# A change to a kernel

A Trainium2 kernel in raw Bass. Each change is traced through the code before it is run; then its result is given, and at the end why.

## The inputs

From the reference program:

~~~python
kernel_name = 'mk_dlrm_tower_d1_rec_r8_6db859'
~~~

The reference program's inputs, by name, type and shape:

~~~text
dense_ctx: float32 [1024, 16]
ids: int32 [1024, 24]
tbl_0: float32 [125000, 16]
tbl_1: float32 [1000, 16]
tbl_2: float32 [1000, 16]
tbl_3: float32 [1000, 16]
tbl_4: float32 [12500, 16]
tbl_5: float32 [12500, 16]
tbl_6: float32 [1250, 16]
tbl_7: float32 [1250, 16]
tbl_8: float32 [1250, 16]
tbl_9: float32 [125000, 16]
tbl_10: float32 [125000, 16]
tbl_11: float32 [12500, 16]
tbl_12: float32 [1250, 16]
tbl_13: float32 [12500, 16]
tbl_14: float32 [12500, 16]
tbl_15: float32 [1250, 16]
tbl_16: float32 [1250, 16]
tbl_17: float32 [1000, 16]
tbl_18: float32 [1250, 16]
tbl_19: float32 [125000, 16]
tbl_20: float32 [1000, 16]
tbl_21: float32 [12500, 16]
tbl_22: float32 [1250, 16]
tbl_23: float32 [125000, 16]
W_top1: float32 [208, 512]
b_top1: float32 [512]
W_top2: float32 [512, 256]
b_top2: float32 [256]
W_top3: float32 [256, 1]
L0_rec_W0: float32 [576, 64]
L0_rec_W1: float32 [1536, 64]
L0_rec_W2: float32 [1536, 64]
~~~

## The kernel

This version passes the check below.

~~~python
from contextlib import ExitStack
import concourse.bass as bass
from concourse import mybir
ALU = mybir.AluOpType
ACT = mybir.ActivationFunctionType
F32 = mybir.dt.float32
BF16 = mybir.dt.bfloat16
I32 = mybir.dt.int32
AX_X = mybir.AxisListType.X
B, F, D, H = 1024, 24, 16, 64
N_TABLES = F
DENSE = 16
TOP1, TOP2 = 512, 256
P = 128
NBLK = B // P
HS = P // 2
NU = 2 * NBLK
DH = D // 2
NT = DH * HS
FP = 2
NC = F // FP
GRP = 8
NG = HS // GRP
GC = F + 1
SHIFTS = [[1, 2, 3, 4, 5], [6, 7, 8, 9, 10], [11, 0, 12]]
ROWS0 = [F * len(s) for s in SHIFTS]
BOTH = [ROWS0[0], ROWS0[1], F]
R0 = ROWS0[0]
NPART = 3
FR = NPART * F
SEL1 = 0
SEL0 = SEL1 + NC * P
SELT = SEL0 + 4 * R0
IDENT = SELT + F
MASK = IDENT + P
N_CONST = MASK + GRP
ORDER = ["c0", "c1", "c2", "c3", "c4", "a", "c5", "b0", "c6", "b1", "c7", "b2", "c8", "c9", "c10", "c11"]
SPREAD = ["c1", "c3", "c5", "c7", "c9", "c11"]
LAST = [w for w in ORDER if w[0] == "c"]
HEAD = ["a", "b0", "b1", "b2"]
def numbers(order):
    return {w: n for n, w in enumerate(w for w in order if w != "a")}
def ring_numbers(order):
    return {w: n for n, w in enumerate(w for w in order if w not in SPREAD)}
NUMBER, RING = numbers(ORDER), ring_numbers(ORDER)
NZ = 3
def cin_tower(nc, t, out):
    with ExitStack() as ctx:
        def sb(name, shape, dt=F32):
            return ctx.enter_context(nc.sbuf_tensor(name, shape, dt))
        def sem(name):
            return ctx.enter_context(nc.semaphore(name))
        ids_sb = sb("ids_sb", [P, NBLK * F], I32)
        idx = sb("idx", [P, F], I32)
        emb = sb("emb", [P, F, D])
        consts = sb("consts", [P, N_CONST])
        sel = sb("sel", [P, MASK], BF16)
        parts = sb("parts", [P, D, NPART, F], BF16)
        rest = sb("rest", [P, F, D])
        xp = sb("xp", [FR, P, D], BF16)
        a0 = sb("a0", [P, 2, NT])
        x1 = sb("x1", [P, 2, 2, NT])
        ab = sb("ab", [P, len(SPREAD), 2, NT])
        prod = sb("prod", [P, NZ, 2, NT])
        x2 = sb("x2", [P, HS, D])
        x2t = sb("x2t", [P, NG, P])
        bd = sb("bd", [P, NG, 2, GRP, GC])
        gram = sb("gram", [P, NC + 1, 2, HS])
        z1h = sb("z1h", [P, 2, HS])
        z3b = sb("z3b", [H, 2, HS])
        za = sb("za", [P, 2, NBLK * HS])
        zb = sb("zb", [H + DENSE, 2, NBLK * HS])
        w0 = sb("w0", [P, 3, H])
        w0t = sb("w0t", [P, 3, H])
        w1 = sb("w1", [P, NC, H])
        w2 = sb("w2", [P, NC, H])
        wt1a = sb("wt1a", [P, TOP1])
        wt1b = sb("wt1b", [H + DENSE, TOP1])
        wt2 = sb("wt2", [P, TOP1 // P, TOP2])
        wt3 = sb("wt3", [P, TOP2 // P])
        bt1 = sb("bt1", [P, TOP1 // P])
        bt2 = sb("bt2", [P, TOP2 // P])
        dense = sb("dense", [P, NBLK, DENSE])
        h1 = sb("h1", [P, TOP1 // P, 2, NBLK * HS])
        h2 = sb("h2", [P, TOP2 // P, 2, NBLK * HS])
        y = sb("y", [1, P, NBLK])
        ps = ctx.enter_context(nc.psum_tensor("ps", [P, 8, 512], F32))
        X1B, X2B, M0, M1 = 4, 5, 6, 7
        ids_loaded = sem("ids_loaded")
        consts_loaded = sem("consts_loaded")
        cin_loaded = sem("cin_loaded")
        dense_loaded = sem("dense_loaded")
        top_loaded = sem("top_loaded")
        idx_ready = sem("idx_ready")
        gathered = sem("gathered")
        sel_ready = sem("sel_ready")
        w0_ready = sem("w0_ready")
        bd_ones = sem("bd_ones")
        high_split = sem("high_split")
        rest_ready = sem("rest_ready")
        mid_split = sem("mid_split")
        low_split = sem("low_split")
        xp_ready = sem("xp_ready")
        xp_copied = sem("xp_copied")
        filled = sem("filled")
        a0_copied = sem("a0_copied")
        x0_stored = sem("x0_stored")
        spread = {w: sem(f"spread_{w}") for w in SPREAD}
        multiplied = sem("multiplied")
        summed = sem("summed")
        x1_copied = sem("x1_copied")
        z1_reduced = sem("z1_reduced")
        z1_added = sem("z1_added")
        x2_copied = sem("x2_copied")
        x0t_ready = sem("x0t_ready")
        bd_built = sem("bd_built")
        x2t_ready = sem("x2t_ready")
        x2t_copied = sem("x2t_copied")
        gram_ready = sem("gram_ready")
        gram_copied = sem("gram_copied")
        z2_copied = sem("z2_copied")
        z3_ready = sem("z3_ready")
        z3b_copied = sem("z3b_copied")
        z3_added = sem("z3_added")
        dense_turned = sem("dense_turned")
        dense_copied = sem("dense_copied")
        h1_ready = sem("h1_ready")
        h1_copied = sem("h1_copied")
        h2_ready = sem("h2_ready")
        h2_copied = sem("h2_copied")
        y_ready = sem("y_ready")
        y_copied = sem("y_copied")
        stored = sem("stored")
        ident = consts[:, IDENT:IDENT + P]
        mask = consts[:, MASK:MASK + GRP]
        def fills_before(u):
            return len(HEAD) + len(RING) * u
        def products_before(u):
            return len(HEAD) - 1 + len(NUMBER) * u
        def slot(r):
            return 2 * (r % 2)
        block = ctx.enter_context(nc.Block())
        @block.sync
        def _(sp):
            sp.dma_start(ids_sb[:, :], t["ids"].rearrange("(s k) f -> s (k f)", k=NBLK)).then_inc(ids_loaded, 16)
            sp.dma_start(consts[:, :], t["consts"]).then_inc(consts_loaded, 16)
            for j, w in ((0, w0), (1, w0t)):
                sp.dma_start(w[0:R0, 0:2, :], t["W0_pairs"][j, 0:2 * R0, :].rearrange("(c r) o -> r c o", c=2)
                             ).then_inc(cin_loaded, 16)
                sp.dma_start(w[0:ROWS0[2], 2, :], t["W0_pairs"][j, 2 * R0:2 * R0 + ROWS0[2], :]
                             ).then_inc(cin_loaded, 16)
            sp.dma_start(w1[:, :, :], t["L0_rec_W1"].rearrange("(c r) o -> r c o", r=P)).then_inc(cin_loaded, 16)
            sp.dma_start(w2[:, :, :], t["L0_rec_W2"].rearrange("(c r) o -> r c o", r=P)).then_inc(cin_loaded, 16)
            sp.dma_start(dense[:, :, :], t["dense_ctx"].rearrange("(s k) c -> s k c", k=NBLK)).then_inc(dense_loaded, 16)
            for rows, src in ((slice(0, H), H), (slice(H, P), 0)):
                sp.dma_start(wt1a[rows, :], t["W_top1"][src:src + H, :]).then_inc(top_loaded, 16)
            sp.dma_start(wt1b[:, :], t["W_top1"][P:P + H + DENSE, :]).then_inc(top_loaded, 16)
            sp.dma_start(wt2[:, :, :], t["W_top2"].rearrange("(r c) m -> r c m", r=P)).then_inc(top_loaded, 16)
            sp.dma_start(wt3[:, :], t["W_top3"].rearrange("(r c) m -> r (c m)", r=P)).then_inc(top_loaded, 16)
            sp.dma_start(bt1[:, :], t["b_top1"].rearrange("(r c) -> r c", r=P)).then_inc(top_loaded, 16)
            sp.dma_start(bt2[:, :], t["b_top2"].rearrange("(r c) -> r c", r=P)).then_inc(top_loaded, 16)
            def spread_x0(u, par, first=False):
                sp.wait_ge(a0_copied, u + 1)
                sp.dma_start(t["x0d"][par, :, :], a0[0:F, :, :].rearrange("f p n -> f (p n)")).then_inc(x0_stored, 16)
                sp.wait_ge(x0_stored, 16 * u + 16)
                for j, w in enumerate(SPREAD):
                    if not first and j > 0:
                        sp.wait_ge(multiplied, products_before(u - 1) + NUMBER[w] + 1)
                    for f2 in range(FP):
                        f = FP * int(w[1:]) + f2
                        sp.dma_start(ab[H * f2:H * f2 + H, j, :, :].rearrange("h p n -> h (p n)"),
                                     t["x0d"][par, f:f + 1, :].to_broadcast([H, 2 * NT])).then_inc(spread[w], 16)
            spread_x0(0, 0, first=True)
            with sp.Fori(0, NBLK - 1) as i:
                spread_x0(2 * i + 1, 1)
                spread_x0(2 * i + 2, 0)
            spread_x0(NU - 1, 1)
            sp.wait_ge(y_copied, 2)
            sp.dma_start(out.rearrange("(a s) k -> a (s k)", a=1), y[:, :, :].rearrange("a s k -> a (s k)")
                         ).then_inc(stored, 16)
            sp.wait_ge(stored, 16)
        N_CIN, N_TOP = 6 * 16, 7 * 16
        @block.gpsimd
        def _(pool):
            def gather():
                for f in range(F):
                    pool.indirect_dma_start(emb[:, f, :], None, t[f"tbl_{f}"],
                                            bass.IndirectOffsetOnAxis(ap=idx[:, f:f + 1], axis=0)
                                            ).then_inc(gathered, 16)
            pool.wait_ge(ids_loaded, 16)
            pool.tensor_copy(idx[:, :], ids_sb[:, 0:F]).then_inc(idx_ready, 1)
            pool.wait_ge(idx_ready, 1)
            with pool.Fori(0, NBLK - 1) as k:
                gather()
                pool.wait_ge(low_split, k + 1)
                pool.tensor_copy(idx[:, :], ids_sb[:, bass.ds(k * F + F, F)]).then_inc(idx_ready, 1)
                pool.wait_ge(idx_ready, k + 2)
            gather()
        @block.scalar
        def _(act):
            def split_high(k):
                act.wait_ge(gathered, (k + 1) * (16 * F))
                act.wait_ge(xp_ready, 2 * k)
                nc.scalar.activation(parts[:, :, 0, :], emb[:, :, :].rearrange("s f d -> s d f"),
                                     ACT.Copy).then_inc(high_split, 1)
            def split_mid(k):
                act.wait_ge(rest_ready, k + 1)
                nc.scalar.activation(parts[:, :, 1, :], rest[:, :, :].rearrange("s f d -> s d f"),
                                     ACT.Copy).then_inc(mid_split, 1)
            def copy_xp(k, h):
                act.wait_ge(xp_ready, 2 * k + h + 1)
                nc.scalar.activation(xp[:, :, DH * h:DH * h + DH].rearrange("r s d -> r d s"),
                                     ps[0:FR, M1, :].bitcast(BF16).rearrange("r (d s) -> r d s", s=P),
                                     ACT.Copy).then_inc(xp_copied, 1)
            def copy_a0(u, n, r):
                act.wait_ge(filled, n + 1)
                s = slot(r)
                nc.scalar.activation(a0[0:R0, :, :], ps[0:R0, s:s + 2, :], ACT.Copy).then_inc(a0_copied, 1)
            def copy_x1(u, par, head=False):
                act.wait_ge(summed, products_before(u - 1) + NUMBER["b2"] + 1 if not head else 3)
                for twice in range(2):
                    for p in range(2):
                        ins = nc.scalar.activation(x1[HS * twice:HS * twice + H, par, p, :],
                                                   ps[HS * p:HS * p + H, X1B, :], ACT.Copy)
                ins.then_inc(x1_copied, 1)
            def copy_x2(u, h, last=False):
                act.wait_ge(summed, products_before(u) + (NC if last else len(NUMBER)))
                nc.scalar.activation(x2[:, :, DH * h:DH * h + DH], ps[:, X2B, :].rearrange("r (s d) -> r s d", d=DH),
                                     ACT.Copy).then_inc(x2_copied, 1)
            def build_bd(k):
                act.wait_ge(x0t_ready, k + 1)
                for j in range(GRP):
                    ins = nc.scalar.activation(bd[:, :, :, j, 0:F].rearrange("r g p f -> r (g p) f"),
                                               ps[:, M0, 0:NG * 2 * F].rearrange("r (a f) -> r a f", f=F),
                                               ACT.Copy, scale=mask[:, j:j + 1])
                ins.then_inc(bd_built, 1)
            def copy_x2t(k, j):
                act.wait_ge(x2t_ready, 2 * k + j + 1)
                nc.scalar.activation(x2t[:, 4 * j:4 * j + 4, :].rearrange("r g c -> r (g c)"), ps[:, M0 + j, :],
                                     ACT.Copy).then_inc(x2t_copied, 1)
            def copy_gram(k, j):
                act.wait_ge(gram_ready, 4 * k + j + 1)
                n = 2 * GRP
                for p in range(2):
                    g = ps[HS * p:HS * p + H, M0 + j % 2, 0:n * GC].rearrange("r (s f) -> r s f", f=GC)
                    for f2 in range(FP):
                        ins = nc.scalar.activation(
                            gram[H * f2:H * f2 + H, 0:NC + 1 - f2, p, n * j:n * j + n].rearrange("r f s -> r s f"),
                            g[:, :, f2:GC:FP], ACT.Copy)
                ins.then_inc(gram_copied, 1)
            def copy_z2(k):
                act.wait_ge(gram_copied, 4 * k + 4)
                nc.scalar.activation(za[0:H, :, bass.ds(k * HS, HS)], gram[0:H, NC, :, :], ACT.Copy
                                     ).then_inc(z2_copied, 1)
            def copy_z3b(k):
                act.wait_ge(z3_ready, k + 1)
                nc.scalar.activation(z3b[:, :, :].rearrange("o p s -> o (p s)"), ps[H:P, M0, 0:P], ACT.Copy
                                     ).then_inc(z3b_copied, 1)
            act.wait_ge(consts_loaded, 16)
            act.wait_ge(dense_turned, 1)
            for p in range(2):
                ins = nc.scalar.activation(
                    zb[H:H + DENSE, p, :].rearrange("c (k s) -> c k s", s=HS),
                    ps[0:DENSE, X1B:X1B + 2, :].rearrange("c b (k s) -> c (b k) s", s=P)[:, :, HS * p:HS * p + HS],
                    ACT.Copy)
            ins.then_inc(dense_copied, 1)
            split_high(0)
            split_mid(0)
            copy_xp(0, 0)
            copy_a0(0, 0, 0)
            copy_x1(0, 0, head=True)
            def odd_step(u, k, last=False):
                copy_x2(u - 1, 0)
                if not last:
                    split_high(k + 1)
                    split_mid(k + 1)
                    copy_xp(k + 1, 0)
                    copy_a0(u + 1, fills_before(u) + RING["a"], RING["a"])
                build_bd(k)
                if not last:
                    copy_x1(u + 1, 0)
            def even_step(u, k, first=False):
                if not first:
                    copy_x2(u - 1, 1)
                copy_xp(k, 1)
                if not first:
                    copy_x2t(k - 1, 0)
                    copy_x2t(k - 1, 1)
                copy_a0(u + 1, fills_before(u) + RING["a"], RING["a"])
                if not first:
                    for j in range(4):
                        copy_gram(k - 1, j)
                copy_x1(u + 1, 1)
                if not first:
                    copy_z2(k - 1)
                    copy_z3b(k - 1)
            even_step(0, 0, first=True)
            with act.Fori(0, NBLK - 1) as i:
                odd_step(2 * i + 1, i)
                even_step(2 * i + 2, i + 1)
            odd_step(NU - 1, NBLK - 1, last=True)
            copy_x2(NU - 1, 1, last=True)
            for j in range(2):
                copy_x2t(NBLK - 1, j)
            for j in range(4):
                copy_gram(NBLK - 1, j)
            copy_z2(NBLK - 1)
            copy_z3b(NBLK - 1)
            act.wait_ge(top_loaded, N_TOP)
            for m in range(TOP1 // P):
                act.wait_ge(h1_ready, m + 1)
                for p in range(2):
                    ins = nc.scalar.activation(h1[:, m, p, :], ps[:, 2 * m + p, :], ACT.Relu, bias=bt1[:, m:m + 1])
                ins.then_inc(h1_copied, 1)
            for m in range(TOP2 // P):
                act.wait_ge(h2_ready, m + 1)
                for p in range(2):
                    ins = nc.scalar.activation(h2[:, m, p, :], ps[:, 2 * m + p, :], ACT.Relu, bias=bt2[:, m:m + 1])
                ins.then_inc(h2_copied, 1)
            for p in range(2):
                act.wait_ge(y_ready, p + 1)
                nc.scalar.activation(y[:, HS * p:HS * p + HS, :],
                                     ps[0:1, 4 + p, :].rearrange("a (k s) -> a s k", k=NBLK),
                                     ACT.Copy).then_inc(y_copied, 1)
        @block.vector
        def _(dve):
            def split_rest(k):
                dve.wait_ge(high_split, k + 1)
                nc.vector.tensor_tensor(rest[:, :, :].rearrange("s f d -> s d f"),
                                        emb[:, :, :].rearrange("s f d -> s d f"), parts[:, :, 0, :],
                                        ALU.subtract).then_inc(rest_ready, 1)
            def split_low(k):
                dve.wait_ge(mid_split, k + 1)
                nc.vector.tensor_tensor(parts[:, :, 2, :], rest[:, :, :].rearrange("s f d -> s d f"),
                                        parts[:, :, 1, :], ALU.subtract).then_inc(low_split, 1)
            def multiply(what, u, par, n, r, fills, products):
                if what in SPREAD:
                    dve.wait_ge(spread[what], 32 * u + 32)
                    x0 = ab[:, SPREAD.index(what), :, :]
                else:
                    dve.wait_ge(filled, fills + r + 1)
                    x0 = ps[:, slot(r):slot(r) + 2, :]
                if not isinstance(products, int) or products + n >= NZ:
                    dve.wait_ge(summed, products + n - NZ + 1)
                rows = P if what[0] == "c" else ROWS0[int(what[1])]
                other = x1[0:rows, par, :, :] if what[0] == "c" else a0[0:rows, :, :]
                nc.vector.tensor_tensor(prod[0:rows, n % NZ, :, :], x0[0:rows], other, ALU.mult
                                        ).then_inc(multiplied, 1)
            def reduce_z1(u, h):
                dve.wait_ge(x1_copied, u + 1)
                nc.vector.tensor_reduce(z1h[:, h, :], ps[:, X1B, :].rearrange("r (s d) -> r s d", d=DH), AX_X, ALU.add
                                        ).then_inc(z1_reduced, 1)
            def add_z1(u, k):
                dve.wait_ge(z1_reduced, u + 1)
                for p in range(2):
                    rows = slice(HS * p, HS * p + H)
                    ins = nc.vector.tensor_tensor(za[H:P, p, bass.ds(k * HS, HS)], z1h[rows, 0, :], z1h[rows, 1, :],
                                                  ALU.add)
                ins.then_inc(z1_added, 1)
            def add_z3(k):
                dve.wait_ge(z3b_copied, k + 1)
                nc.vector.tensor_tensor(zb[0:H, :, bass.ds(k * HS, HS)],
                                        ps[0:H, M0, 0:P].rearrange("o (p s) -> o p s", p=2), z3b[:, :, :],
                                        ALU.add).then_inc(z3_added, 1)
            def step(u, k, par, first=False, last=False):
                order = LAST if last else ORDER
                number, ring = numbers(order), ring_numbers(order)
                for q, what in enumerate(order):
                    if what == "a":
                        continue
                    if what == "c0":
                        dve.wait_ge(x1_copied, u + 1)
                    if what == "b0":
                        dve.wait_ge(a0_copied, u + 2)
                    multiply(what, u, par, number[what], ring.get(what), fills_before(u), products_before(u))
                    if q == 0:
                        reduce_z1(u, par)
                    if q == 1 and par == 1 and not last:
                        split_rest(k + 1)
                    if q == 2 and par == 1 and not last:
                        split_low(k + 1)
                    if q == 3 and par == 1:
                        add_z1(u, k)
                if par == 0 and not first:
                    add_z3(k - 1)
            dve.wait_ge(consts_loaded, 16)
            nc.vector.tensor_copy(sel[:, :], consts[:, 0:MASK]).then_inc(sel_ready, 1)
            nc.vector.tensor_copy(bd[:, :, :, :, F].rearrange("r g p j -> r (g p) j"),
                                  mask.unsqueeze(1).to_broadcast([P, 2 * NG, GRP])).then_inc(bd_ones, 1)
            dve.wait_ge(cin_loaded, N_CIN)
            for c in range(3):
                ins = nc.vector.tensor_tensor(w0[0:BOTH[c], c, :], w0[0:BOTH[c], c, :], w0t[0:BOTH[c], c, :], ALU.add)
            ins.then_inc(w0_ready, 1)
            split_rest(0)
            split_low(0)
            dve.wait_ge(a0_copied, 1)
            for j in range(3):
                multiply(f"b{j}", 0, 0, j, 1 + j, 0, 0)
            step(0, 0, 0, first=True)
            with dve.Fori(0, NBLK - 1) as i:
                step(2 * i + 1, i, 1)
                step(2 * i + 2, i + 1, 0)
            step(NU - 1, NBLK - 1, 1, last=True)
            add_z3(NBLK - 1)
        @block.tensor
        def _(pe):
            def fill(what, r, h, free):
                s = slot(r)
                if free is not None:
                    pe.wait_ge(*free)
                if what[0] == "c":
                    col, m = SEL1 + int(what[1:]) * P, P
                else:
                    j = 0 if what == "a" else 1 + int(what[1])
                    col, m = SEL0 + j * R0, R0 if what == "a" else ROWS0[j - 1]
                for p in range(2):
                    ins = nc.tensor.matmul(ps[0:m, s + p, :], sel[0:FR, col:col + m],
                                           xp[:, HS * p:HS * p + HS, DH * h:DH * h + DH],
                                           start=True, stop=True)
                ins.then_inc(filled, 1)
            def contract(what, n):
                j = int(what[1:])
                if what[0] == "c":
                    rows, w, bank, end = P, w1[:, j, :], X2B, NC - 1
                else:
                    rows, w, bank, end = ROWS0[j], w0[0:ROWS0[j], j, :], X1B, 2
                for p in range(2):
                    ins = nc.tensor.matmul(ps[HS * p:HS * p + H, bank, :], w, prod[0:rows, n % NZ, p, :],
                                           start=j == 0, stop=j == end)
                ins.then_inc(summed, 1)
            def build_xp(k, h):
                turned = ps[0:FR, M1, :].bitcast(BF16)
                for d in range(DH):
                    ins = nc.tensor.transpose(turned[:, P * d:P * d + P],
                                              parts[:, DH * h + d, :, :].rearrange("s n f -> s (n f)"),
                                              sel[:, IDENT:IDENT + P])
                ins.then_inc(xp_ready, 1)
            def turn_x0(k):
                for g in range(NG):
                    for p in range(2):
                        c = F * (2 * g + p)
                        s = HS * p + GRP * g
                        ins = nc.tensor.matmul(ps[:, M0, c:c + F], xp[:, s:s + GRP, :].rearrange("r s d -> r (s d)"),
                                               sel[0:FR, SELT:SELT + F], start=True, stop=True)
                ins.then_inc(x0t_ready, 1)
            def turn_x2(k, j):
                for g in range(4):
                    gg = 4 * j + g
                    ins = nc.tensor.transpose(ps[:, M0 + j, P * g:P * g + P], x2[:, GRP * gg:GRP * gg + GRP, :].rearrange("r s d -> r (s d)"), ident)
                ins.then_inc(x2t_ready, 1)
            def grams(k, j):
                n = GRP * GC
                for g in range(2):
                    gg = 2 * j + g
                    for p in range(2):
                        ins = nc.tensor.matmul(ps[HS * p:HS * p + H, M0 + j % 2, n * g:n * g + n],
                                               x2t[:, gg, HS * p:HS * p + H],
                                               bd[:, gg, p, :, :].rearrange("r j f -> r (j f)"), start=True, stop=True)
                ins.then_inc(gram_ready, 1)
            def layer3(c0, c1):
                half = NC // 2
                for c in range(c0, c1):
                    for n in range(2):
                        ins = nc.tensor.matmul(ps[H * n:H * n + H, M0, 0:P], w2[:, c + half * n, :],
                                               gram[:, c + half * n, :, :].rearrange("r p s -> r (p s)"),
                                               start=c == 0, stop=c == half - 1)
                if c1 == half:
                    ins.then_inc(z3_ready, 1)
            def gram_extra(k, q, tail=False):
                if q == 3:
                    pe.wait_ge(x2_copied, 2 * k + 2)
                    pe.wait_ge(bd_built, k + 1)
                    turn_x2(k, 0)
                if q == 4:
                    if not tail:
                        pe.wait_ge(xp_copied, 2 * k + 4)
                    turn_x2(k, 1)
                if q == 6:
                    pe.wait_ge(x2t_copied, 2 * k + 1)
                    grams(k, 0)
                if q == 7:
                    pe.wait_ge(x2t_copied, 2 * k + 2)
                    grams(k, 1)
                if q == 9:
                    pe.wait_ge(gram_copied, 4 * k + 1)
                    grams(k, 2)
                if q == 11:
                    pe.wait_ge(gram_copied, 4 * k + 2)
                    grams(k, 3)
                if q == 13:
                    if tail:
                        pe.wait_ge(gram_copied, 4 * k + 4)
                    layer3(0, 3)
                if q == 14:
                    layer3(3, 6)
            def extra(k, par, q, first, last):
                if par == 0:
                    if q == 1:
                        pe.wait_ge(xp_copied, 2 * k + 1)
                        build_xp(k, 1)
                    if not first:
                        gram_extra(k - 1, q)
                else:
                    if q == 2:
                        pe.wait_ge(xp_copied, 2 * k + 2)
                        turn_x0(k)
                    if q == 4 and not last:
                        pe.wait_ge(low_split, k + 2)
                        build_xp(k + 1, 0)
            def step(u, k, par, first=False, last=False):
                order, before = LAST if last else ORDER, HEAD if first else ORDER
                number, ring = numbers(order), ring_numbers(order)
                back = {w: n - len(numbers(before)) for w, n in numbers(before).items()}
                ring_names = list(ring_numbers(before))[-2:] + list(ring)
                names = before[-2:] + order
                for q, what in enumerate(order):
                    if q == 13 and par == 0 and not first:
                        pe.wait_ge(gram_copied, 4 * k)
                    waited = None
                    if what in ring:
                        r = ring[what]
                        reader = ring_names[r]
                        if what == "a":
                            pe.wait_ge(xp_copied, 2 * k + 2 + par)
                        if reader == "a":
                            free = (a0_copied, u + 2)
                        else:
                            waited = back[reader] if r < 2 else number[reader]
                            free = (multiplied, products_before(u) + waited + 1)
                        fill(what, r, 1 - par if what[0] != "c" else par, free)
                    old = names[q]
                    if old != "a":
                        n = back[old] if q < 2 else number[old]
                        if n != waited:
                            pe.wait_ge(multiplied, products_before(u) + n + 1)
                        if old == "c0" and not first:
                            pe.wait_ge(x2_copied, u)
                        if old == "b0":
                            pe.wait_ge(z1_reduced, u + 1)
                        contract(old, n)
                    extra(k, par, q, first, last)
            pe.wait_ge(consts_loaded, 16)
            pe.wait_ge(dense_loaded, 16)
            for k in range(NBLK):
                ins = nc.tensor.transpose(ps[0:DENSE, X1B + k // 4, P * (k % 4):P * (k % 4) + P], dense[:, k, :], ident)
            ins.then_inc(dense_turned, 1)
            pe.wait_ge(sel_ready, 1)
            pe.wait_ge(low_split, 1)
            build_xp(0, 0)
            pe.wait_ge(xp_copied, 1)
            pe.wait_ge(w0_ready, 1)
            pe.wait_ge(cin_loaded, N_CIN)
            pe.wait_ge(bd_ones, 1)
            pe.wait_ge(dense_copied, 1)
            fill("a", 0, 0, None)
            fill("b0", 1, 0, None)
            fill("b1", 2, 0, (a0_copied, 1))
            fill("b2", 3, 0, (multiplied, 1))
            contract("b0", 0)
            step(0, 0, 0, first=True)
            with pe.Fori(0, NBLK - 1) as i:
                step(2 * i + 1, i, 1)
                step(2 * i + 2, i + 1, 0)
            step(NU - 1, NBLK - 1, 1, last=True)
            done = products_before(NU - 1) + NC
            for n in (NC - 2, NC - 1):
                pe.wait_ge(multiplied, done - NC + n + 1)
                contract(f"c{n}", n)
            for q in range(len(ORDER)):
                gram_extra(NBLK - 1, q, tail=True)
            pe.wait_ge(top_loaded, N_TOP)
            pe.wait_ge(z3_added, NBLK)
            pe.wait_ge(z2_copied, NBLK)
            pe.wait_ge(z1_added, NBLK)
            for m in range(TOP1 // P):
                cols = slice(m, TOP1, TOP1 // P)
                for w, x, start in ((wt1a, za, True), (wt1b, zb, False)):
                    for p in range(2):
                        ins = nc.tensor.matmul(ps[:, 2 * m + p, :], w[:, cols], x[:, p, :], start=start, stop=not start)
                ins.then_inc(h1_ready, 1)
            for m in range(TOP2 // P):
                for c in range(TOP1 // P):
                    pe.wait_ge(h1_copied, c + 1)
                    for p in range(2):
                        ins = nc.tensor.matmul(ps[:, 2 * m + p, :], wt2[:, c, m:TOP2:TOP2 // P], h1[:, c, p, :],
                                               start=c == 0, stop=c == TOP1 // P - 1)
                ins.then_inc(h2_ready, 1)
            for p in range(2):
                for c in range(TOP2 // P):
                    pe.wait_ge(h2_copied, c + 1)
                    ins = nc.tensor.matmul(ps[0:1, 4 + p, :], wt3[:, c:c + 1], h2[:, c, p, :],
                                           start=c == 0, stop=c == TOP2 // P - 1)
                ins.then_inc(y_ready, 1)
def selections():
    import numpy as np
    c = np.zeros((P, N_CONST), np.float32)
    for part in range(NPART):
        for f in range(F):
            row = F * part + f
            c[row, SEL1 + f * H:SEL1 + f * H + H] = 1
            for j in range(R0 // F):
                c[row, SEL0 + F * j + f] = 1
            for n, shifts in enumerate(SHIFTS):
                for j, shift in enumerate(shifts):
                    c[row, SEL0 + R0 * (1 + n) + F * j + (f - shift) % F] = 1
            c[row, SELT + f] = 1
    c[:, IDENT:IDENT + P] = np.eye(P)
    c[:, MASK:MASK + GRP] = np.repeat(np.eye(GRP), D, axis=0)
    return c
def pair_rows(w):
    import numpy as np
    w = w.reshape(F, F, H)
    f = np.concatenate([np.arange(F) for s in SHIFTS for _ in s])
    g = np.concatenate([(np.arange(F) + shift) % F for s in SHIFTS for shift in s])
    return np.stack([w[f, g], w[g, f]])
_INS = ["dense_ctx", "ids"] + [f"tbl_{i}" for i in range(N_TABLES)] + [
    "W_top1", "b_top1", "W_top2", "b_top2", "W_top3", "L0_rec_W1", "L0_rec_W2"]
def kernel(**inputs):
    import numpy as _np
    import concourse.bacc as _bacc
    from concourse import mybir as _mybir
    from concourse.bass_utils import run_bass_kernel_spmd as _run
    nc = _bacc.Bacc("TRN2", target_bir_lowering=False, num_devices=1)
    arrays = {name: _np.ascontiguousarray(inputs[name]) for name in _INS}
    arrays["W0_pairs"] = _np.ascontiguousarray(pair_rows(_np.asarray(inputs["L0_rec_W0"])))
    arrays["consts"] = selections()
    tensors = {
        name: nc.dram_tensor(f"in_{name}_dram", a.shape, _mybir.dt.from_np(a.dtype), kind="ExternalInput").ap()
        for name, a in arrays.items()
    }
    tensors["x0d"] = nc.dram_tensor("x0d", (2, F, 2 * NT), _mybir.dt.float32, kind="Internal").ap()
    out = nc.dram_tensor("out_0_dram", (B, 1), _mybir.dt.float32, kind="ExternalOutput").ap()
    cin_tower(nc, tensors, out)
    r = _run(nc, [{f"in_{name}_dram": a for name, a in arrays.items()}], core_ids=[0])
    return r.results[0]["out_0_dram"]
~~~

## The check

Each version is built for the chip and then run in the instruction-level simulator with its race detector on. The run must end, and the outputs must be finite and agree with the reference within bounds. A version can fail by a data race, a semaphore race, a deadlock, NaN or inf, wrong values, a read of memory that it has not written, or a refusal by the build. The simulator fills memory that was never written with NaN and refuses most reads of bytes that still belong to an earlier tile.

## Change 1, to the kernel above

~~~diff
--- before.py
+++ after.py
@@ -34,7 +34,7 @@
 IDENT = SELT + F
 MASK = IDENT + P
 N_CONST = MASK + GRP
-ORDER = ["c0", "c1", "c2", "c3", "c4", "a", "c5", "b0", "c6", "b1", "c7", "b2", "c8", "c9", "c10", "c11"]
+ORDER = ["c0", "c1", "c2", "c3", "c4", "c5", "a", "c6", "b0", "b1", "c7", "b2", "c8", "c9", "c10", "c11"]
 SPREAD = ["c1", "c3", "c5", "c7", "c9", "c11"]
 LAST = [w for w in ORDER if w[0] == "c"]
 HEAD = ["a", "b0", "b1", "b2"]
@@ -43,7 +43,8 @@
 def ring_numbers(order):
     return {w: n for n, w in enumerate(w for w in order if w not in SPREAD)}
 NUMBER, RING = numbers(ORDER), ring_numbers(ORDER)
-NZ = 3
+NZ = 5
+LAG = 3
 def cin_tower(nc, t, out):
     with ExitStack() as ctx:
         def sb(name, shape, dt=F32):
@@ -333,7 +334,7 @@
                 dve.wait_ge(mid_split, k + 1)
                 nc.vector.tensor_tensor(parts[:, :, 2, :], rest[:, :, :].rearrange("s f d -> s d f"),
                                         parts[:, :, 1, :], ALU.subtract).then_inc(low_split, 1)
-            def multiply(what, u, par, n, r, fills, products):
+            def multiply(what, u, par, n, r, fills, products, shift=0):
                 if what in SPREAD:
                     dve.wait_ge(spread[what], 32 * u + 32)
                     x0 = ab[:, SPREAD.index(what), :, :]
@@ -344,7 +345,7 @@
                     dve.wait_ge(summed, products + n - NZ + 1)
                 rows = P if what[0] == "c" else ROWS0[int(what[1])]
                 other = x1[0:rows, par, :, :] if what[0] == "c" else a0[0:rows, :, :]
-                nc.vector.tensor_tensor(prod[0:rows, n % NZ, :, :], x0[0:rows], other, ALU.mult
+                nc.vector.tensor_tensor(prod[0:rows, (n + shift) % NZ, :, :], x0[0:rows], other, ALU.mult
                                         ).then_inc(multiplied, 1)
             def reduce_z1(u, h):
                 dve.wait_ge(x1_copied, u + 1)
@@ -395,7 +396,7 @@
             split_low(0)
             dve.wait_ge(a0_copied, 1)
             for j in range(3):
-                multiply(f"b{j}", 0, 0, j, 1 + j, 0, 0)
+                multiply(f"b{j}", 0, 0, j, 1 + j, 0, 0, shift=NZ - 3)
             step(0, 0, 0, first=True)
             with dve.Fori(0, NBLK - 1) as i:
                 step(2 * i + 1, i, 1)
@@ -501,7 +502,7 @@
                     if not first:
                         gram_extra(k - 1, q)
                 else:
-                    if q == 2:
+                    if q == LAG:
                         pe.wait_ge(xp_copied, 2 * k + 2)
                         turn_x0(k)
                     if q == 4 and not last:
@@ -512,7 +513,7 @@
                 number, ring = numbers(order), ring_numbers(order)
                 back = {w: n - len(numbers(before)) for w, n in numbers(before).items()}
                 ring_names = list(ring_numbers(before))[-2:] + list(ring)
-                names = before[-2:] + order
+                names = before[-LAG:] + order
                 for q, what in enumerate(order):
                     if q == 13 and par == 0 and not first:
                         pe.wait_ge(gram_copied, 4 * k)
@@ -530,7 +531,7 @@
                         fill(what, r, 1 - par if what[0] != "c" else par, free)
                     old = names[q]
                     if old != "a":
-                        n = back[old] if q < 2 else number[old]
+                        n = back[old] if q < LAG else number[old]
                         if n != waited:
                             pe.wait_ge(multiplied, products_before(u) + n + 1)
                         if old == "c0" and not first:
@@ -556,14 +557,13 @@
             fill("b0", 1, 0, None)
             fill("b1", 2, 0, (a0_copied, 1))
             fill("b2", 3, 0, (multiplied, 1))
-            contract("b0", 0)
             step(0, 0, 0, first=True)
             with pe.Fori(0, NBLK - 1) as i:
                 step(2 * i + 1, i, 1)
                 step(2 * i + 2, i + 1, 0)
             step(NU - 1, NBLK - 1, 1, last=True)
             done = products_before(NU - 1) + NC
-            for n in (NC - 2, NC - 1):
+            for n in range(NC - LAG, NC):
                 pe.wait_ge(multiplied, done - NC + n + 1)
                 contract(f"c{n}", n)
             for q in range(len(ORDER)):
~~~

### Trace

1. The diff, hunk by hunk.
- `ORDER`: `a` moves from position 5 to 6, `b0` to 8 and `b1` to 9. This changes `NUMBER` and `RING`.
- `NZ` 3→5 (slots of `prod`); new constant `LAG = 3`.
- `multiply` gains `shift`, used only in the `prod` slot index.
- Head multiplies pass `shift=NZ - 3`.
- `extra`: `turn_x0` (bank M0, `x0t_ready`) runs at q == LAG instead of q == 2.
- PE `step`: `names = before[-LAG:] + order`.
- PE `step`: `back[old] if q < LAG`.
- PE prologue: `contract("b0", 0)` is removed.
- PE epilogue: the tail contracts run over `range(NC - LAG, NC)`.

2. New numbering. `ORDER` is c0 c1 c2 c3 c4 c5 a c6 b0 b1 c7 b2 c8 c9 c10 c11. Without `a`: c0..c6 = 0..6, b0 = 7, b1 = 8, c7 = 9, b2 = 10, c8..c11 = 11..14, which is 15 products. `RING`: c0 0, c2 1, c4 2, a 3, c6 4, b0 5, b1 6, b2 7, c8 8, c10 9. The length is 10, which is even, so `slot(r)` alternates across steps. Both sides derive from the same lists.

3. Space for `prod`: NT = 8·64 = 512, so one slot is 2·512·4 = 4096 B and the growth is 8192 B per partition. The large tensors are ab 24576, prod 20480, h1 16384, bd 12800, consts 8704, x1 8192 and h2 8192. All tensors together come to about 162.7 KB per partition, against roughly 208 KiB usable. This closes.

4. Do the `prod` slots agree between DVE and PE? 15 % 5 = 0, so `n % NZ` continues across full steps. Head b0, b1, b2 are written at (0+2), (1+2), (2+2) = slots 2, 3, 4. PE reads them in step 0 with `back` = n − 3 = −3, −2, −1, and −3 % 5 = 2, −2 % 5 = 3, −1 % 5 = 4. They agree. In a middle step, c9, c10, c11 have `back` 12−15, 13−15, 14−15 = −3, −2, −1, again slots 2, 3, 4, while DVE wrote 12 % 5 = 2, 3, 4. Agreed.

5. Is a slot overwritten before it is contracted? `dve.wait_ge(summed, products + n - NZ + 1)`: in step 0 `products` = 3, and n = 2 writes slot 2 after `summed` ≥ 1, which is head b0's contraction. n = 0 and 1 use unused slots 0 and 1, and 3+0 and 3+1 are below 5, so no wait is made or needed. This closes.

6. Does the tail take each product once? The last step has 12 places with names c9 c10 c11 c0 … c8, so c9, c10 and c11 remain, and `range(9, 12)` takes them with `done - NC + n + 1`. A full step ends at names[15] = order[12] = c8, which leaves c9, c10, c11 for the next. This closes.

7. What waits went with the removed `contract("b0", 0)`? It was called directly, outside `step`, so its only order came from the earlier `pe.wait_ge(multiplied, 1)` inside `fill("b2", 3, 0, (multiplied, 1))`. In the changed text head b0 is contracted inside `step(0, 0, 0, first=True)`: `before` = HEAD = a b0 b1 b2, `before[-3:]` = b0 b1 b2, so `names[0]` = "b0". Before the change `before[-2:]` was b1, b2, so head b0 never went through the loop.

8. PE at step 0, q = 0. `what` = c0, r = 0. `ring_names` starts with b1, b2, so `reader` = b1, `waited` = back["b1"] = −2 and `free` = (multiplied, 3−2+1 = 2). Head b0 and b1 are filled, DVE multiplies both with no `summed` wait, so 2 is reached and c0 is filled into slot 0. Then `old` = "b0", n = −3, which differs from −2, so `pe.wait_ge(multiplied, 1)` passes. The next conditions: `if old == "c0" and not first` is not met; `if old == "b0": pe.wait_ge(z1_reduced, u + 1)` is met, with u = 0, so PE waits for `z1_reduced` ≥ 1 before contracting head b0. That line has no `first` or q test.

9. Who raises `z1_reduced`, and can it happen before that contract? The only increment is in `reduce_z1`, run by DVE at q == 0 of its `step`, and in step 0 that is after `dve.wait_ge(x1_copied, 1)` for c0 and again inside `reduce_z1`. `x1_copied` is raised only by ACT's `copy_x1`; the first is `copy_x1(0, 0, head=True)`, which waits `summed` ≥ 3. `summed` is raised only by `contract`. With `contract("b0", 0)` gone, no contract has run before PE's wait, so `summed` = 0.
The cycle: PE waits for `z1_reduced` 1 ← DVE waits for `x1_copied` 1 ← ACT waits for `summed` 3 ← PE's head contracts. No other queue breaks it: SP only loads, spreads `ab` and stores, and Pool only gathers.

10. Does everything before that point run? DVE passes `sel_ready`, `bd_ones`, `w0_ready`, the splits, `a0_copied` ≥ 1, and the three head multiplies needing `filled` 2, 3 and 4. `fill("b1")` waits `a0_copied` 1, raised by ACT `copy_a0(0, 0, 0)` after `filled` 1. `fill("b2")` waits `multiplied` 1. These are met, then ACT stops in `copy_x1`. The slots written are distinct and no new pair of accesses lacks a wait up to here, so no race or bad read precedes the stop.

11. Remaining places, briefly. `turn_x0` at q = 3 still follows the c0 contract, which now also sits at q = 3. That contract's `multiplied` wait comes from a DVE instruction after the previous step's `add_z3`, and DVE queues are strict FIFO as the Trainium skill states, so M0's reader is behind it. In even steps `turn_x2` at q = 3 waits `x2_copied`, whose last c11 contract is at q = 2, so it can be met. For steps after the first, names[0..2] are c9, c10, c11, and b0 appears at q = 11, long after `reduce_z1`, so the `z1_reduced` wait there is harmless. Only the first step is caught.

12. Weighing. The slot arithmetic, tail and ring bookkeeping hold. The head b0 contract, now routed through the loop, picks up a wait on a reduction that depends on it. This happens on every schedule, at the very first place of step 0, before any output is formed. The forecast is a hang with PE, ACT and DVE waiting on one another.

Verdict before the run: it deadlocks (chance of passing: 2 in 100).

### Result

The version deadlocked.

~~~text
DeadlockException: Deadlock detected!
simulate(): machine quiescent with 50 timeline(s) still parked — deadlock:
  core 0 I-1591: parked on SemWait { wait: SyncWait { sync_type: semaphore, id: 113, ant_name: Some("low_split"), wait_mode: sem_ge_reg, wait_value: None, wait_reg: Some("Pool_tmp_275") }, receive_overhead_ns: 8 }
  core 0 I-380: parked on SemWait { wait: SyncWait { sync_type: semaphore, id: 126, ant_name: Some("summed"), wait_mode: sem_ge_imm, wait_value: Some(3), wait_reg: None }, receive_overhead_ns: 8 }
[cut]
~~~

## Trying a fix

Step 9 found it. ACT's `copy_x1(0, 0, head=True)` is I-380's `summed` wait for 3, which counts the three head contracts; PE stops before the first, on `z1_reduced`. Pool's I-1591 on `low_split` is likely downstream. The repair: head b0 contracts without that wait, later b0s keep it.

~~~diff
--- before.py
+++ after.py
@@ -537,5 +537,5 @@
                         if old == "c0" and not first:
                             pe.wait_ge(x2_copied, u)
-                        if old == "b0":
+                        if old == "b0" and q >= LAG:
                             pe.wait_ge(z1_reduced, u + 1)
                         contract(old, n)
~~~

Head b0 is the first write to X1B after `dense_copied`, so it needs no reduction. b0 at q = 11 of every full step still waits for `z1_reduced`, which DVE raises after x1 is copied. The three head contracts then release `copy_x1`. No count or space changes. Recounting the five `prod` slots, ring readers, M0, M1, X2B and the tail finds no second cycle; the remaining risk is an unseen race in the moved order. Chance of passing: 93 in 100.

The patched version passed the check.

The pass confirms that the cycle is gone and that no second fault showed behind it in this run; the patched version was not run on a chip. The patch cures the fault: it drops one wait for head b0 only and adds no order. The new `ORDER`, `NZ = 5` and `LAG = 3` all stay, so nothing of the change is given up. The printed messages show only ACT's wait on `summed` and Pool's on `low_split`. That PE stood at the `z1_reduced` wait is read from the code, and the pass of a patch that changes that wait alone bears it out.

## Why change 1 failed

The rule comes from the code: a wait must not depend on an increment that can come only after it in its own queue. Before the change, head b0 was contracted by a direct call that carried no `z1_reduced` wait. None was needed, because no earlier z1 sits in X1B, and `dense_copied` already guards its previous reader. A chip would hang too (not run), because these are ordinary semaphore waits.

The trace in hindsight. Steps 7 to 9 decided it, and they hold in what the cycle needs.

Step 9 is false in "Pool only gathers": Pool also runs `pool.tensor_copy(idx[:, :], ...)` and raises `idx_ready`. Neither touches the cycle, so the conclusion stands. Step 1 is false that `b1` moves: it is at position 9 in both lists, and what moves besides `a` and `b0` is `c5`, from 6 to 5, and `c6`, from 8 to 7. Step 7 overstates "its only order": the prologue's earlier waits, `w0_ready` and `dense_copied` among them, also ordered that contract. In step 10, "The slots written are distinct" holds for `prod` only: in `ps`, `a`, `b1` and `c0` all fill slot 0, and the waits on `a0_copied` and `multiplied` keep those fills apart.

The failing run settled the hang only and did not reach the later places of step 11. The patched version ran through them and passed, which agrees with the slot, ring and tail counts of steps 2 and 4 to 6.

To carry over. When a software pipeline's lag grows and a hand-written prologue call moves into the loop body, check each wait that the loop attaches to that item in the first step, and ask whether its increment depends on the item itself.
